# A change to a kernel

A Trainium2 kernel in raw Bass. Each change is traced through the code before it is run; then its result is given, and at the end why.

## The inputs

From the reference program:

~~~python
kernel_name = 'mk_xattn_ffn_d1_seqx_r4_d2e700'
~~~

The reference program's inputs, by name, type and shape:

~~~text
x: float32 [4, 512, 256]
ctx_1024: float32 [4, 64, 256]
L0_xattn_Wq: float32 [256, 256]
L0_xattn_bq: float32 [256]
L0_xattn_Wk: float32 [256, 256]
L0_xattn_bk: float32 [256]
L0_xattn_Wv: float32 [256, 256]
L0_xattn_bv: float32 [256]
L0_xattn_We: float32 [256, 256]
L0_xattn_be: float32 [256]
L0_ffn_router_w: float32 [256, 8]
L0_ffn_router_b: float32 [8]
L0_ffn_expert_up: float32 [8, 1024, 256]
L0_ffn_expert_down: float32 [8, 256, 1024]
~~~

## The kernel

This version passes the check below. Parts that the changes do not touch are left out, as marked.

~~~python
from contextlib import ExitStack
import concourse.bass as bass
from concourse import mybir
from concourse.alu_op_type import AluOpType as ALU
F32 = mybir.dt.float32
F32R = mybir.dt.float32r
BF16 = mybir.dt.bfloat16
I32 = mybir.dt.int32
U32 = mybir.dt.uint32
ACT = mybir.ActivationFunctionType
AX_X = mybir.AxisListType.X
P = 128
B, L, D = 4, 512, 256
S, H, HE = 64, 16, 16
NE, FF, TOPK = 8, 1024, 2
T = B * L
LT = L // P
NTOK = T // P
# ... lines 19 to 35 stand in the diff
NCONST = _at
EARLY = CONST["sel"][0]
def constants():
    import numpy as np
    c = np.zeros((P, NCONST), np.float32)
    p = np.arange(P)
    def part(name):
        a, b = CONST[name]
        return c[:, a:b]
# ... lines 45 to 51 left out
    for r in range(32):
        for j in range(8):
            sel[r, j] = (r % H) == 2 * j + p // S
        head = 8 * (r // 2 % 2) + 2 * (r // 4 % 4) + r % 2
        for k in range(KD):
            feat[r, k] = head == 8 * k + p // HE
# ... lines 58 to 67 stand in the diff
    part("expert")[:] = np.arange(NE)
    return c
def build(nc, x, ctx_t, ctx_t2, wq, wk, wv, we, bqk, bv, be, router_w, router_b, up, down, const, out, rows):
    with ExitStack() as ctx:
        def sb(name, shape, dt=F32):
            return ctx.enter_context(nc.sbuf_tensor(name, shape, dt))
        def ps(name, shape, dt=F32):
            return ctx.enter_context(nc.psum_tensor(name, shape, dt))
        def sem(name):
            return ctx.enter_context(nc.semaphore(name))
        cst = sb("cst", [P, NCONST])
        def c(name):
            a, b = CONST[name]
            return cst[:, a:b]
        sel_r = sb("sel_r", [P, 8, P], F32R)
        feat_r = sb("feat_r", [P, KD, P], F32R)
        zero_r = sb("zero_r", [P, P], F32R)
# ... lines 85 to 96 left out
        kT_h, kT_l = sb("kT_h", [P, KD, B * S]), sb("kT_l", [P, KD, B * S])
        v_all = sb("v_all", [P, B, D])
        xall = sb("xall", [P, NTOK, D])
        stat1 = sb("stat1", [P, NTOK, 6])
        mv1 = sb("mv1", [P, NTOK, 2])
        var1 = sb("var1", [P, NTOK])
# ... lines 103 to 110 stand in the diff
        nmxT = sb("nmxT", [P, L], F32R)
        prob = sb("prob", [P, 4, L])
        wraw = prob
        av = sb("av", [P, KD, L])
        den = sb("den", [P, L])
# ... lines 116 to 123 left out
        xr = sb("xr", [P, LT, XROW])
        x2T = sb("x2T", [P, LT, KD, P])
# ... lines 126 to 137 left out
        pk = sb("pk", [P, TOPK, LT, NE])
        rank = sb("rank", [P, TOPK * LT])
        cmp = sb("cmp", [P, TOPK * LT, COLS - 1])
        ltile, lrow, key, val = (sb(n, [P, TOPK * LT]) for n in ("ltile", "lrow", "key", "val"))
# ... lines 142 to 191 stand in the diff
            sem(n) for n in "v_nmh v_nml v_rden v_rdh v_rdl v_att v_at v_x1".split())
        v_stat2, v_var2, v_xn2, v_lg, v_pr, v_top, v_mk, v_msum = (
# ... lines 194 to 213 stand in the diff
            x_t = x.rearrange("(t p) d -> p t d", p=P)
            sp.dma_start(xall[:, 0:LT, :], x_t[:, 0:LT, :]).then_inc(d_x0, 16)
            sp.dma_start(cst[:, 0:EARLY], const[:, 0:EARLY]).then_inc(d_const, 16)
# ... lines 217 to 224 left out
            sp.dma_start(xall[:, LT:NTOK, :], x_t[:, LT:NTOK, :]).then_inc(d_x, 16)
            sp.dma_start(raw_w(2), rows_of(wv)).then_inc(d_v, 16)
            sp.dma_start(ctxT2[:, :, :, :].rearrange("p k b s -> p k (b s)"), rows_of(ctx_t2)).then_inc(d_v, 16)
            sp.dma_start(raw_w(3), rows_of(we)).then_inc(d_we, 16)
            sp.dma_start(cst[:, EARLY:NCONST], const[:, EARLY:NCONST]).then_inc(d_sel, 16)
            sp.wait_ge(g_rw, 1)
            sp.dma_start(rw[:, :, 0:NE], rows_of(router_w)).then_inc(d_w, 16)
# ... lines 232 to 243 stand in the diff
                sp.dma_start(raw01[:, 0, :], up[bass.ds(i, 1)].rearrange("a p n -> (a p) n")).then_inc(d_raw01, 16)
                sp.dma_start(raw01[:, 1, :], down[bass.ds(i, 1)].rearrange("a p n -> (a p) n")).then_inc(d_raw01, 16)
            def store(g):
                sp.wait_ge(v_x1, 2 * g + 2)
                sp.dma_start(out[bass.ds(g * L, L), :].rearrange("(t p) d -> p t d", p=P),
                             xall[:, bass.ds(g * LT, LT), :]).then_inc(d_x1, 16)
                sp.wait_ge(v_comb, g + 1)
                sp.dma_start(rows[bass.ds(g * L, L), :].rearrange("(t p) d -> p t d", p=P),
                             xr[:, :, :]).then_inc(d_rows, 16)
            load01(0)
            with sp.Fori(1, B) as i:
                load01(i)
                store(i - 1)
            store(B - 1)
# ... lines 258 to 264 stand in the diff
                    .then_inc(d_rawd, 16)
        @block.gpsimd
        def _(pool):
            g = nc.gpsimd
            g.memset(rw[:, :, :], 0.0).then_inc(g_rw, 1)
            g.memset(prime[:, 3:4], 0.0).then_inc(g_zero, 1)
# ... lines 271 to 276 stand in the diff
                pool.wait_ge(a_at, KD * b + 2)
                g.tensor_tensor(at_l[:, 1, :], av[:, 1, :], at_h[:, 1, :].bitcast(F32), ALU.subtract)\
                    .then_inc(g_at, 1)
# ... lines 280 to 323 left out
            pool.wait_ge(g_zero, 4)
            key_blocks(0)
            pool.wait_ge(d_w, 64)
            residual(0)
            value_blocks(0)
# ... lines 329 to 336 stand in the diff
                att_low(i - 1)
                halves_rstd2(i - 1)
                value_blocks(i)
                low01(i)
# ... lines 341 to 391 stand in the diff
            def attention_constants():
                act.wait_ge(d_const, 16)
                a.activation(upper_bf[:, :], c("upper"), ACT.Identity).then_inc(a_const, 1)
                a.activation(ones_bf[:, :], c("ones"), ACT.Identity).then_inc(a_const, 1)
                act.wait_ge(d_sel, 16)
# ... lines 397 to 502 left out
            rden_turn(B - 1)
            att_high(B - 1)
# ... lines 505 to 564 stand in the diff
            v.memset(seen[:, :], 0.0).then_inc(v_seen, 1)
            v.memset(seen_bf[:, :], 0.0).then_inc(v_seen, 1)
            def settle(n):
                v.memset(prime[:, n:n + 1], 0.0)
# ... lines 569 to 810 left out
            dve.wait_ge(p_fin, 1)
            v.tensor_scalar(slot[:, 0:NE * COLS], bankM[:, 0:NE * COLS], c("spare"), None, ALU.add)\
                .then_inc(v_slot, 1)
            v.tensor_scalar(slot[:, NE * COLS:MAPC], c("iota")[:, 0:32], 0.0, c("spare"), ALU.mult, ALU.add)\
                .then_inc(v_slot, 1)
            dve.wait_ge(v_done, 1)
# ... lines 817 to 926 stand in the diff
            ident = c("ident")
            def three(out_, left_h, left_l, right_h, right_l, first, last):
                mm(out_, left_h, right_h, start=first, stop=False)
                mm(out_, left_h, right_l, start=False, stop=False)
                return mm(out_, left_l, right_h, start=False, stop=last)
            def keys():
                pe.wait_ge(d_k, 48)
                for k in range(KD):
                    for d in range(KD):
                        last = mm(bankC[:, k, 0:B * S], wraw[:, 1, d * D + k * P:d * D + (k + 1) * P], ctxT[:, d, :],
                                  start=(d == 0), stop=(d == KD - 1))
                    last.then_inc(p_kv, 1)
            def values_of_two(n):
                pe.wait_ge(d_v, 32)
                for h in range(2):
                    for d in range(KD):
                        last = mm(bankA[:, n, h * D:(h + 1) * D], ctxT2[:, d, 2 * n + h, :],
                                  wraw[:, 2, d * D:(d + 1) * D], start=(d == 0), stop=(d == KD - 1))
                last.then_inc(p_kv, 1)
            def x_turn(b, n):
                if not (isinstance(b, int) and b == 0 and n == 0):
                    pe.wait_ge(v_xT, 2 * b + n)
                for t in range(2):
                    pe.wait_ge(v_xn, LT * b + 2 * n + t + 1)
                    for k in range(KD):
                        o = (t * KD + k) * P
                        last = nc.tensor.transpose(bankB1[:, o:o + P], xn[:, 2 * n + t, k * P:(k + 1) * P], ident)
                last.then_inc(p_xT, 1)
            def project_q(b):
# ... lines 956 to 958 left out
                for k in (1, 0):
# ... lines 960 to 962 left out
                    for d in range(KD):
                        last = three(bankB[k][:, :], wq_h[:, d, o], wq_l[:, d, o], xnT_h[:, d, :], xnT_l[:, d, :],
# ... lines 965 to 978 left out
            def max_turn(b):
                pe.wait_ge(v_nml, b + 1)
                for t in range(LT):
                    last = nc.tensor.transpose(bankC[:, 2, t * P:(t + 1) * P], nmx[:, t, :], ident)
# ... lines 983 to 1007 left out
            def den_turn(b):
                pe.wait_ge(a_den, b + 1)
                pe.wait_ge(a_av, KD * b + 1)
                for t in range(LT):
                    last = nc.tensor.transpose(bankA[:, 0, t * P:(t + 1) * P], den[:, t * P:(t + 1) * P], ident)
# ... lines 1013 to 1045 left out
            def logits(b):
                pe.wait_ge(v_x1, 2 * b + 2)
                for k in range(KD):
                    for t in range(LT):
                        pe.wait_ge(a_x2T, 2 * b + t // 2 + 1)
                        last = mm(bankB0[32 * t:32 * t + 32, 0:P], rw[:, k, :], x2T[:, t, k, :],
# ... lines 1052 to 1056 left out
            def positions(b, counts):
# ... lines 1058 to 1061 left out
                if last_batch:
                    everyone = counts[:, LT * NE:(LT + 1) * NE]
                    mm(everyone, ones_bf[:, :], seen_bf[:, :], start=True, stop=False, skip_group_check=True)
                    for t in range(LT):
                        mm(everyone, ones_bf[:, :], msum_bf[:, t, :], start=False, stop=(t == LT - 1),
                           skip_group_check=True)
# ... lines 1068 to 1074 left out
            def slots(b, half):
                for q in range(4 * half, 4 * half + 4):
                    pe.wait_ge(v_hot, 8 * b + q + 1)
                    pe.wait_ge(v_put, 8 * b + q + 1)
                    mm(bankM[:, 0:P], hot[:, q % 4, :], put[:, q % 4, :], start=False, stop=False,
                       skip_group_check=True).then_inc(p_map, 1)
# ... lines 1081 to 1138 left out
            pe.wait_ge(v_done, 1)
            slots(B - 1, 0)
# ... lines 1141 to 1215 stand in the diff
    from concourse.bass_utils import run_bass_kernel_spmd
    a = {k: np.asarray(v_) for k, v_ in inputs.items()}
    ctx_ = a["ctx_1024"]
    up = a["L0_ffn_expert_up"].transpose(0, 2, 1).reshape(2 * NE, P, FF)
    down = a["L0_ffn_expert_down"].transpose(0, 2, 1).reshape(NE, 2, 4, P, D).transpose(0, 1, 3, 2, 4)
# ... lines 1221 to 1237 left out
    rows = nc.dram_tensor("rows", (T + P, XROW), F32, kind="Internal").ap()
# ... lines 1239 to 1241 left out
~~~

## The check

Each version is built for the chip and then run in the instruction-level simulator with its race detector on. The run must end, and the outputs must be finite and agree with the reference within bounds. A version can fail by a data race, a semaphore race, a deadlock, NaN or inf, wrong values, a read of memory that it has not written, or a refusal by the build. The simulator fills memory that was never written with NaN and refuses most reads of bytes that still belong to an earlier tile.

## Change 1, to the kernel above

~~~diff
--- before.py
+++ after.py
@@ -19,17 +19,18 @@
 KD = D // P
 KF = FF // P
 MINT = 2
-NT = T * TOPK // P + MINT * (NE - TOPK)
-NTAB = NT + 3
 EPS = 1e-5
 SCALE = HE ** -0.5
 XROW = D + NE
 COLS = NTOK
 MAPC = NE * COLS + 32
+SPARE = NE * COLS
+UNITS = COLS // 2
+W2 = 2 * P
 _at = 0
 CONST = {}
 for _name, _n in (("ident", P), ("iota", P), ("upper", P), ("ones", P), ("head", 8), ("densel", 2 * 32),
-                  ("tile", 1), ("tile2", 1), ("step", COLS - 1), ("flip", NE), ("token", NTOK), ("spare", 1),
+                  ("step", COLS - 1), ("token", NTOK), ("spare", 1),
                   ("power", 16), ("expert", NE), ("sel", 8 * P), ("feat", KD * P)):
     CONST[_name] = (_at, _at + _n)
     _at += _n
@@ -58,10 +59,7 @@
     for k in range(2):
         for h in range(2):
             part("densel").reshape(P, 2, 32)[h * S:(h + 1) * S, k, 2 * k + h] = 1
-    part("tile")[:] = p[:, None]
-    part("tile2")[:] = p[:, None] - 2
     part("step")[:] = P * np.arange(1, COLS)
-    part("flip")[:] = [0] + [1 if e % 2 else -1 for e in range(1, NE)]
     part("token")[:] = P * np.arange(NTOK) + p[:, None] - T
     part("spare")[:] = T + p[:, None]
     part("power")[:] = -0.5
@@ -103,8 +101,9 @@
         rstd1 = sb("rstd1", [P, NTOK])
         xn = sb("xn", [P, LT, D])
         xnT_h, xnT_l = sb("xnT_h", [P, KD, L], F32R), sb("xnT_l", [P, KD, L], F32R)
-        q_h, q_l = sb("q_h", [P, KD, L], F32R), sb("q_l", [P, KD, L], F32R)
-        kbd_h, kbd_l = sb("kbd_h", [P, KD, 8, S], F32R), sb("kbd_l", [P, KD, 8, S], F32R)
+        qk_h, qk_l = sb("qk_h", [P, 2, KD, L], F32R), sb("qk_l", [P, 2, KD, L], F32R)
+        q_h, q_l = qk_h[:, 0, :, :], qk_l[:, 0, :, :]
+        kbd_h, kbd_l = (part[:, 1, :, :].rearrange("p k (h s) -> p k h s", h=8) for part in (qk_h, qk_l))
         vbd = sb("vbd", [P, 8, 32])
         nmax = sb("nmax", [P, LT, H])
         nmx = sb("nmx", [P, LT, P])
@@ -142,50 +141,40 @@
         hot = sb("hot", [P, 4, P], F32R)
         put = sb("put", [P, 4, P], F32R)
         slot = sb("slot", [P, MAPC], I32)
-        ntile, tend, tbeg = (sb(n, [P, NE]) for n in ("ntile", "tend", "tbeg"))
+        ntile, nunit, uend = (sb(n, [P, NE]) for n in ("ntile", "nunit", "uend"))
         big = sb("big", [P, NE, COLS - 1])
-        on = sb("on", [P, NE])
-        onb = sb("onb", [P, NE])
-        onf = sb("onf", [P, NE])
-        onf2 = sb("onf2", [P, NE])
-        te1, tb, tone, tsec, tlt, par2, tsp, traw, pair = (
-            sb(n, [P, 1]) for n in ("te1", "tb", "tone", "tsec", "tlt", "par2", "tsp", "traw", "pair"))
-        pack = sb("pack", [P, 8])
-        tab = sb("tab", [8, NTAB], I32)
-        w_i, tcol_i, split_i, te_i, tpar_i = (tab[i:i + 1, :] for i in range(5))
-        nt_i = tab[5:6, 0:1]
+        tab = sb("tab", [1, 2 * NE + 1], I32)
         raw01 = sb("raw01", [P, 2, 1024])
         up_w = sb("up_w", [P, 2, 2, KD, FF], F32R)
         dn_w = sb("dn_w", [P, 2, KF, 2, D], F32R)
         idx_g = sb("idx_g", [P, 2], I32)
-        idx_s = sb("idx_s", [P, 1], I32)
-        gate = sb("gate", [P, NTAB])
+        idx_s = sb("idx_s", [P, 2], I32)
+        gate = sb("gate", [P, 2, 2, NE])
         prime = sb("prime", [P, 14])
+        spot = sb("spot", [1, 10])
         raw = xall[:, :, :].rearrange("p t d -> p (t d)")
-        hbuf = raw01[:, 0, :]
-        y = x2T[:, 0, :, :].rearrange("p k l -> p (k l)")
-        osb = x2T[:, 1, :, :].rearrange("p k l -> p (k l)")
-        xT_h, xT_l = xnT_h[:, 0, 0:D], xnT_l[:, 0, 0:D]
-        hT_h = q_h[:, :, :].rearrange("p k l -> p (k l)")
-        hT_l = q_l[:, :, :].rearrange("p k l -> p (k l)")
+        hbuf = raw01[:, :, :].rearrange("p a n -> p (a n)")
+        y = x2T[:, 0:2, :, :].rearrange("p t k l -> p t (k l)")
+        xT_h, xT_l = xnT_h[:, 0, :], xnT_l[:, 0, :]
+        hT_h, hT_l = (part[:, :, :, :].rearrange("p a k l -> p (a k l)") for part in (qk_h, qk_l))
         bankM = ps("bankM", [P, 512])
         bankA = ps("bankA", [P, 2, 512])
         bankB0 = ps("bankB0", [P, 512])
         bankB1 = ps("bankB1", [P, 512])
         bankC = ps("bankC", [P, 3, 512])
         bankB = [bankB0, bankB1]
-        d_const, d_sel, d_x0, d_x, d_zero = (sem(n) for n in ("d_const", "d_sel", "d_x0", "d_x", "d_zero"))
+        d_const, d_sel, d_x0, d_x = (sem(n) for n in ("d_const", "d_sel", "d_x0", "d_x"))
         d_k, d_q, d_v, d_we, d_w = (sem(n) for n in ("d_k", "d_q", "d_v", "d_we", "d_w"))
         d_x1, d_rows = sem("d_x1"), sem("d_rows")
         d_raw01, d_rawu, d_rawd = sem("d_raw01"), sem("d_rawu"), sem("d_rawd")
-        d_gather = [sem("d_gather0"), sem("d_gather1")]
+        d_gather = sem("d_gather")
         d_add = sem("d_add")
         a_const, a_wsplit, a_k, a_v, a_xT, a_q, a_nmT, a_exp = (
             sem(n) for n in "a_const a_wsplit a_k a_v a_xT a_q a_nmT a_exp".split())
         a_av, a_den, a_rdT, a_at, a_x2T, a_ex, a_lgT, a_w01 = (
             sem(n) for n in "a_av a_den a_rdT a_at a_x2T a_ex a_lgT a_w01".split())
-        a_fxT, a_fhT, a_gelu, a_osb, a_whi = (
-            sem(n) for n in "a_fxT a_fhT a_gelu a_osb a_whi".split())
+        a_fxT, a_gelu, a_y, a_whi = (
+            sem(n) for n in "a_fxT a_gelu a_y a_whi".split())
         v_wsplit, v_k, v_stat1, v_var1, v_xn, v_xT, v_q, v_max = (
             sem(n) for n in "v_wsplit v_k v_stat1 v_var1 v_xn v_xT v_q v_max".split())
         v_nmh, v_nml, v_rden, v_rdh, v_rdl, v_att, v_at, v_x1 = (
@@ -194,20 +183,36 @@
             sem(n) for n in "v_stat2 v_var2 v_xn2 v_lg v_pr v_top v_mk v_msum".split())
         v_seen, v_comb, v_mbf, v_mtot, v_pos, v_key, v_hot, v_put = (
             sem(n) for n in "v_seen v_comb v_mbf v_mtot v_pos v_key v_hot v_put".split())
-        v_pack, v_tab, v_slot, v_done, v_fxT, v_gate, v_fhT, v_y = (
-            sem(n) for n in "v_pack v_tab v_slot v_done v_fxT v_gate v_fhT v_y".split())
-        v_wlo, = (
-            sem(n) for n in "v_wlo".split())
+        v_tab, v_slot, v_done, v_fxT, v_gate, v_fhh, v_fhT, v_y0, v_si, v_wlo = (
+            sem(n) for n in "v_tab v_slot v_done v_fxT v_gate v_fhh v_fhT v_y0 v_si v_wlo".split())
         g_zero, g_kbd, g_vbd, g_rstd1, g_res, g_rstd2, g_rw, g_w01 = (
             sem(n) for n in "g_zero g_kbd g_vbd g_rstd1 g_res g_rstd2 g_rw g_w01".split())
-        g_gi, g_si, g_at, g_vb = (
-            sem(n) for n in "g_gi g_si g_at g_vb".split())
+        g_gi, g_at, g_vb = (
+            sem(n) for n in "g_gi g_at g_vb".split())
         p_kv, p_xT, p_q, p_s, p_nmT, p_sT, p_av, p_denT = (
             sem(n) for n in "p_kv p_xT p_q p_s p_nmT p_sT p_av p_denT".split())
         p_rdT, p_bc, p_proj, p_x2T, p_lg, p_pos, p_map, p_lgT = (
             sem(n) for n in "p_rdT p_bc p_proj p_x2T p_lg p_pos p_map p_lgT".split())
-        p_fin, p_tab, p_fxT, p_fhT, p_up, p_dn = (
-            sem(n) for n in "p_fin p_tab p_fxT p_fhT p_up p_dn".split())
+        p_fin, p_fxT, p_up, p_dn = (
+            sem(n) for n in "p_fin p_fxT p_up p_dn".split())
+        def tiles_of(eng, e):
+            return eng.value_load(tab[0:1, bass.ds(e, 1)], min_val=MINT, max_val=COLS)
+        def units_before(eng, e):
+            return 0 if isinstance(e, int) and e == 0 else \
+                eng.value_load(tab[0:1, bass.ds(NE + e, 1)], min_val=1, max_val=NE * UNITS)
+        def every_expert(eng, expert):
+            expert(0, 0, None)
+            with eng.Fori(0, NE // 2 - 1) as i:
+                expert(2 * i + 1, 1, 0)
+                expert(2 * i + 2, 0, 1)
+            expert(NE - 1, 1, None)
+        def later_units(eng, tiles, pair, single):
+            with eng.Fori(1, UNITS) as u:
+                with eng.If(tiles > 2 * u):
+                    with eng.If(tiles > 2 * u + 1):
+                        pair(u)
+                    with eng.Else():
+                        single(u)
         block = ctx.enter_context(nc.Block())
         @block.sync
         def _(sp):
@@ -232,12 +237,6 @@
             sp.dma_start(bv_b[:, :], bv.rearrange("(a n) -> a n", a=1).broadcast_to([P, D])).then_inc(d_w, 16)
             sp.dma_start(be_b[:, :], be.rearrange("(a n) -> a n", a=1).broadcast_to([P, D])).then_inc(d_w, 16)
             sp.dma_start(rb[:, :], router_b.rearrange("(a n) -> a n", a=1).broadcast_to([P, NE])).then_inc(d_w, 16)
-            sp.wait_ge(g_zero, 2)
-            zeros = zero_r[:, :].bitcast(F32)
-            zeros_d = zeros.rearrange("p (a n) -> p a n", a=1).broadcast_to([P, KD, P])
-            sp.dma_start(rows[T:T + P, 0:D].rearrange("p (a n) -> p a n", a=KD), zeros_d).then_inc(d_zero, 16)
-            sp.dma_start(rows[T:T + P, D:XROW], zeros[:, 0:NE]).then_inc(d_zero, 16)
-            sp.dma_start(out[T:T + P, :].rearrange("p (a n) -> p a n", a=KD), zeros_d).then_inc(d_zero, 16)
             def load01(i):
                 if not (isinstance(i, int) and i == 0):
                     sp.wait_ge(g_w01, 2 * i)
@@ -258,7 +257,7 @@
             sp.wait_ge(d_x1, 16 * B)
             for e in range(2, NE):
                 if e > 2:
-                    sp.wait_ge(v_wlo, 8 + 4 * (e - 2))
+                    sp.wait_ge(v_wlo, 16 + 8 * (e - 2))
                 sp.dma_start(raw[:, 0:2048].rearrange("p (h n) -> p h n", h=2), up[2 * e:2 * e + 2].rearrange("h p n -> p h n"))\
                     .then_inc(d_rawu, 16)
                 sp.dma_start(raw[:, 2048:4096].rearrange("p (h n) -> p h n", h=2), down[2 * e:2 * e + 2].rearrange("h p n -> p h n"))\
@@ -271,6 +270,12 @@
             g.memset(zero_r[:, :].bitcast(F32), 0.0).then_inc(g_zero, 1)
             g.memset(nmx[:, :, :], 0.0).then_inc(g_zero, 1)
             g.memset(rdm[:, :, :], 0.0).then_inc(g_zero, 1)
+            pool.wait_ge(g_zero, 2)
+            zeros = zero_r[:, :].bitcast(F32)
+            zeros_d = zeros.rearrange("p (a n) -> p a n", a=1).broadcast_to([P, KD, P])
+            g.dma_start(rows[T:T + P, 0:D].rearrange("p (a n) -> p a n", a=KD), zeros_d).then_inc(d_add, 16)
+            g.dma_start(rows[T:T + P, D:XROW], zeros[:, 0:NE]).then_inc(d_add, 16)
+            g.dma_start(out[T:T + P, :].rearrange("p (a n) -> p a n", a=KD), zeros_d).then_inc(d_add, 16)
             def rstd(out_, var_, n):
                 return g.tensor_tensor(out_, var_, c("power")[:, 0:n], ALU.pow)
             def att_low(b):
@@ -329,8 +334,8 @@
             pool.wait_ge(v_var1, 2)
             rstd(rstd1[:, LT:NTOK], var1[:, LT:NTOK], NTOK - LT).then_inc(g_rstd1, 1)
             low01(0)
-            def settle():
-                g.tensor_tensor(prime[0:1, 2:3], prime[0:1, 3:4], prime[0:1, 3:4], ALU.add)
+            def settle(n):
+                g.tensor_tensor(spot[0:1, n:n + 1], prime[0:1, 3:4], prime[0:1, 3:4], ALU.add)
             with pool.Fori(1, B) as i:
                 key_blocks(i)
                 residual(i)
@@ -341,51 +346,46 @@
             halves_rstd2(B - 1)
             pool.wait_ge(v_slot, 2)
             pool.wait_ge(d_rows, 16 * B)
-            pool.wait_ge(d_zero, 48)
+            pool.wait_ge(d_add, 48)
             pool.wait_ge(d_x1, 16 * B)
-            def gather(t, ring, nth, col=None):
-                if col is None:
-                    col = pool.value_load(tcol_i[:, bass.ds(t, 1)], min_val=0, max_val=MAPC - 1)
-                if not (isinstance(t, int) and t < 2):
-                    pool.wait_ge(d_gather[ring], 16 * nth)
-                g.tensor_copy(idx_g[:, ring:ring + 1], slot[:, bass.ds(col, 1)]).then_inc(g_gi, 1)
-                pool.wait_ge(g_gi, t + 1)
-                if not (isinstance(t, int) and t < 2):
-                    pool.wait_ge(p_fxT, t - 1)
-                    pool.wait_ge(v_gate, t - 1)
-                settle()
-                g.indirect_dma_start(xr[:, ring, :], None, rows, bass.IndirectOffsetOnAxis(idx_g[:, ring:ring + 1], 0),
-                                     bounds_check=T + P - 1).then_inc(d_gather[ring], 16)
-            def add(t):
-                col = pool.value_load(tcol_i[:, bass.ds(t, 1)], min_val=0, max_val=MAPC - 1)
-                if not (isinstance(t, int) and t == 0):
-                    pool.wait_ge(d_add, 16 * t)
-                g.tensor_copy(idx_s[:, :], slot[:, bass.ds(col, 1)]).then_inc(g_si, 1)
-                pool.wait_ge(g_si, t + 1)
-                pool.wait_ge(v_y, t + 1)
-                settle()
-                g.indirect_dma_start(out, bass.IndirectOffsetOnAxis(idx_s[:, 0:1], 0), y, None,
-                                     bounds_check=T + P - 1, compute_op=ALU.add).then_inc(d_add, 16)
-            gather(0, 0, 0, col=0)
-            gather(1, 1, 0, col=1)
+            def gather(n, col):
+                first = isinstance(n, int) and n == 0
+                if not first:
+                    pool.wait_ge(d_gather, 32 * n)
+                    settle(2)
+                g.tensor_copy(idx_g[:, :], slot[:, bass.ds(col, 2)]).then_inc(g_gi, 1)
+                pool.wait_ge(g_gi, n + 1)
+                if not first:
+                    pool.wait_ge(p_fxT, n)
+                    pool.wait_ge(v_gate, n)
+                settle(4)
+                for t in range(2):
+                    g.indirect_dma_start(xr[:, t, :], None, rows, bass.IndirectOffsetOnAxis(idx_g[:, t:t + 1], 0),
+                                         bounds_check=T + P - 1).then_inc(d_gather, 16)
+            def add(n):
+                pool.wait_ge(v_si, n)
+                pool.wait_ge(d_add, 32 * n + 16)
+                for t in range(2):
+                    pool.wait_ge(a_y, 2 * n + 1 + t)
+                    settle(8 + t)
+                    g.indirect_dma_start(out, bass.IndirectOffsetOnAxis(idx_s[:, t:t + 1], 0), y[:, t, :], None,
+                                         bounds_check=T + P - 1, compute_op=ALU.add).then_inc(d_add, 16)
+            gather(0, 0)
             pool.wait_ge(v_tab, 1)
-            nt = pool.value_load(nt_i, min_val=MINT * NE, max_val=NT)
-            gather(2, 0, 1)
-            gather(3, 1, 1)
-            add(0)
-            with pool.Fori(1, NT // 2) as u:
-                t = 2 * u
-                with pool.If(nt > t):
-                    gather(t + 2, 0, u + 1)
-                    add(t - 1)
-                    with pool.If(nt > t + 1):
-                        gather(t + 3, 1, u + 1)
-                        add(t)
-                        with pool.If(nt < t + 3):
-                            add(t + 1)
-                    with pool.Else():
-                        add(t)
-            pool.wait_ge(d_add, 16 * nt)
+            def expert(e, buf, prep):
+                tiles, before = tiles_of(pool, e), units_before(pool, e)
+                def unit(u):
+                    gather(before + u, e * COLS + 2 * u)
+                    add(before + u)
+                if not (isinstance(e, int) and e == 0):
+                    unit(0)
+                later_units(pool, tiles, unit, unit)
+            every_expert(pool, expert)
+            units = units_before(pool, NE)
+            gather(units, SPARE)
+            add(units)
+            add(units + 1)
+            pool.wait_ge(d_add, 32 * units + 80)
         @block.scalar
         def _(act):
             a = nc.scalar
@@ -505,60 +505,61 @@
             x2_turn(B - 1)
             logit_copy(B - 1)
             router_exp(B - 1)
-            a.activation(prime[:, 0:1], c("ones")[:, 0:1], ACT.Gelu).then_inc(a_whi, 8)
-            def x_high_f(t):
-                act.wait_ge(p_fxT, t + 1)
-                a.activation(xT_h, bankA[:, 0, 0:D], ACT.Identity).then_inc(a_fxT, 1)
-            def h_high(t):
-                for n in range(2):
-                    act.wait_ge(p_fhT, 2 * t + n + 1)
-                    a.activation(hT_h[:, n * 512:(n + 1) * 512], bankB[n][:, :], ACT.Identity).then_inc(a_fhT, 1)
-            def gelu(t, n):
-                act.wait_ge(p_up, 2 * t + n + 1)
-                a.activation(hbuf[:, n * 512:(n + 1) * 512], bankC[:, n, :], ACT.Gelu).then_inc(a_gelu, 1)
-            def low_part(t):
-                act.wait_ge(p_dn, t + 1)
-                act.wait_ge(v_gate, t + 1)
-                a.activation(osb, bankC[:, 2, D:2 * D], ACT.Identity, scale=gate[:, bass.ds(t, 1)]).then_inc(a_osb, 1)
-            def weights_high(sp_e, other, nraw, half):
-                with act.If(sp_e > 1):
-                    act.wait_ge(d_rawd if half else d_rawu, 16 * nraw)
-                    for n in range(2):
-                        if half:
-                            a.activation(dn_w[:, bass.ds(other, 1), 4 * n:4 * n + 4, 0, :].rearrange("p a c n -> p (a c) n"),
-                                 raw[:, 2048 + n * 1024:2048 + (n + 1) * 1024].rearrange("p (c n) -> p c n", c=4), ACT.Identity)\
-                                     .then_inc(a_whi, 1)
-                        else:
-                            a.activation(up_w[:, 0, bass.ds(other, 1), n, :], raw[:, n * FF:(n + 1) * FF], ACT.Identity)\
-                                .then_inc(a_whi, 1)
+            act.wait_ge(v_y0, 1)
+            a.activation(prime[:, 0:1], c("ones")[:, 0:1], ACT.Gelu).then_inc(a_y, 4)
+            def x_high_f(n):
+                act.wait_ge(p_fxT, n + 1)
+                a.activation(xT_h, bankA[:, 0, :], ACT.Identity).then_inc(a_fxT, 1)
+            def weights_high(e, buf, pieces):
+                for q in pieces:
+                    act.wait_ge(d_rawd if q >= 4 else d_rawu, 16 * (e - 1))
+                    src = raw[:, q * 512:(q + 1) * 512]
+                    if q >= 4:
+                        a.activation(dn_w[:, buf, 2 * q - 8:2 * q - 6, 0, :], src.rearrange("p (c n) -> p c n", c=2),
+                                     ACT.Identity).then_inc(a_whi, 1)
+                    else:
+                        a.activation(up_w[:, 0, buf, q // 2, (q % 2) * 512:(q % 2 + 1) * 512], src, ACT.Identity)\
+                            .then_inc(a_whi, 1)
+            def gelu(n, b, inc):
+                act.wait_ge(p_up, 4 * n + inc * (b + 1))
+                a.activation(hbuf[:, b * 512:(b + 1) * 512], bankC[:, b % 3, :], ACT.Gelu).then_inc(a_gelu, inc)
             x_high_f(0)
-            gelu(0, 0)
-            x_high_f(1)
-            gelu(0, 1)
-            h_high(0)
             act.wait_ge(v_tab, 1)
-            nt = act.value_load(nt_i, min_val=MINT * NE, max_val=NT)
-            def tile(t):
-                gelu(t, 0)
-                x_high_f(t + 1)
-                gelu(t, 1)
-                split = act.value_load(split_i[:, bass.ds(t, 1)], min_val=2, max_val=127)
-                sp_e, other, nraw = split // 16, 1 - split % 2, split // 2 % 8
-                weights_high(sp_e, other, nraw, 0)
-                low_part(t - 1)
-                h_high(t)
-                weights_high(sp_e, other, nraw, 1)
-            tile(1)
-            with act.Fori(1, NT // 2) as u:
-                t = 2 * u
-                with act.If(nt > t):
-                    tile(t)
-                    with act.If(nt > t + 1):
-                        tile(t + 1)
-                        with act.If(nt < t + 3):
-                            low_part(t + 1)
-                    with act.Else():
-                        low_part(t)
+            def expert(e, buf, prep):
+                tiles, before = tiles_of(act, e), units_before(act, e)
+                def gate_of(n, t):
+                    return gate_flat[:, bass.ds((n % 2) * 2 * NE + t * NE + e, 1)]
+                def result(n, t, inc):
+                    act.wait_ge(p_dn, 2 * n + t + inc)
+                    act.wait_ge(v_gate, n + 1)
+                    act.wait_ge(d_add, 32 * n + 80)
+                    a.activation(y[:, t, :], bankB0[:, t * D:(t + 1) * D], ACT.Identity, scale=gate_of(n, t))\
+                        .then_inc(a_y, inc)
+                def pair(u, ahead=None):
+                    n = before + u
+                    gelu(n, 0, 1)
+                    gelu(n, 1, 1)
+                    if ahead is not None:
+                        weights_high(e + 1, ahead, (0,))
+                    gelu(n, 2, 1)
+                    if ahead is not None:
+                        weights_high(e + 1, ahead, (1,))
+                    gelu(n, 3, 1)
+                    x_high_f(n + 1)
+                    if ahead is not None:
+                        weights_high(e + 1, ahead, range(2, 8))
+                    result(n, 0, 1)
+                    result(n, 1, 1)
+                def single(u):
+                    n = before + u
+                    gelu(n, 0, 2)
+                    gelu(n, 1, 2)
+                    x_high_f(n + 1)
+                    result(n, 0, 2)
+                pair(0, prep)
+                later_units(act, tiles, pair, single)
+            gate_flat = gate[:, :, :, :].rearrange("p r t e -> p (r t e)")
+            every_expert(act, expert)
         @block.vector
         def _(dve):
             v = nc.vector
@@ -817,110 +818,79 @@
             v.tensor_reduce(ntile[:, :], big[:, :, :], AX_X, ALU.add).then_inc(v_done, 1)
             dve.wait_ge(v_done, 2)
             v.tensor_scalar(ntile[:, :], ntile[:, :], 1.0, float(MINT), ALU.add, ALU.max).then_inc(v_done, 1)
-            dve.wait_ge(v_done, 3)
-            v.tensor_tensor_scan(tend[:, :], c("ones")[:, 0:NE], ntile[:, :], 0.0, ALU.mult, ALU.add)\
+            v.tensor_reduce(nunit[:, :], big[:, :, 1:COLS - 1:2], AX_X, ALU.add).then_inc(v_done, 1)
+            dve.wait_ge(v_done, 4)
+            v.tensor_scalar(nunit[:, :], nunit[:, :], 1.0, None, ALU.add).then_inc(v_done, 1)
+            dve.wait_ge(v_done, 5)
+            v.tensor_tensor_scan(uend[:, :], c("ones")[:, 0:NE], nunit[:, :], 0.0, ALU.mult, ALU.add)\
                 .then_inc(v_done, 1)
-            dve.wait_ge(v_done, 4)
-            v.tensor_tensor(tbeg[:, :], tend[:, :], ntile[:, :], ALU.subtract).then_inc(v_done, 1)
-            dve.wait_ge(v_done, 5)
-            v.tensor_scalar(on[:, :], tbeg[:, :], c("tile"), None, ALU.is_le).then_inc(v_done, 1)
-            v.scalar_tensor_tensor(out=onb[:, :], in0=tbeg[:, :], scalar=c("tile"), in1=tbeg[:, :],
-                                   op0=ALU.is_le, op1=ALU.mult).then_inc(v_done, 1)
-            v.scalar_tensor_tensor(out=onf[:, :], in0=tbeg[:, :], scalar=c("tile"), in1=c("flip"),
-                                   op0=ALU.is_le, op1=ALU.mult).then_inc(v_done, 1)
-            v.scalar_tensor_tensor(out=onf2[:, :], in0=tbeg[:, :], scalar=c("tile2"), in1=c("flip"),
-                                   op0=ALU.is_le, op1=ALU.mult).then_inc(v_done, 1)
-            v.tensor_copy(pack[:, 5:8], tend[:, NE - 1:NE].broadcast_to([P, 3])).then_inc(v_done, 1)
-            dve.wait_ge(v_done, 9)
-            v.tensor_reduce(te1[:, :], on[:, :], AX_X, ALU.add).then_inc(v_done, 1)
-            v.tensor_reduce(tb[:, :], onb[:, :], AX_X, ALU.max).then_inc(v_done, 1)
-            v.tensor_reduce(pack[:, 4:5], onf[:, :], AX_X, ALU.add).then_inc(v_done, 1)
-            v.tensor_reduce(par2[:, :], onf2[:, :], AX_X, ALU.add).then_inc(v_done, 1)
-            dve.wait_ge(v_done, 12)
-            v.tensor_scalar(tone[:, :], tb[:, :], -1.0, c("tile"), ALU.mult, ALU.add).then_inc(v_done, 1)
-            v.tensor_scalar(tlt[:, :], te1[:, :], float(NE) - 0.5, None, ALU.is_lt).then_inc(v_done, 1)
-            v.tensor_scalar(pack[:, 3:4], te1[:, :], -1.0, None, ALU.add).then_inc(v_done, 1)
-            dve.wait_ge(v_done, 16)
-            v.tensor_scalar(tsec[:, :], tone[:, :], 1.0, tlt[:, :], ALU.is_equal, ALU.mult).then_inc(v_done, 1)
-            v.scalar_tensor_tensor(out=pair[:, :], in0=pack[:, 4:5], scalar=2.0, in1=par2[:, :],
-                                   op0=ALU.mult, op1=ALU.add).then_inc(v_done, 1)
-            dve.wait_ge(v_done, 17)
-            v.scalar_tensor_tensor(out=pack[:, 1:2], in0=pack[:, 3:4], scalar=float(COLS), in1=tone[:, :],
-                                   op0=ALU.mult, op1=ALU.add).then_inc(v_done, 1)
-            dve.wait_ge(v_done, 18)
-            v.tensor_tensor(tsp[:, :], te1[:, :], tsec[:, :], ALU.mult).then_inc(v_done, 1)
-            dve.wait_ge(v_done, 19)
-            v.scalar_tensor_tensor(out=pack[:, 0:1], in0=pack[:, 3:4], scalar=4.0, in1=pair[:, :],
-                                   op0=ALU.mult, op1=ALU.add).then_inc(v_done, 1)
-            dve.wait_ge(v_done, 21)
-            v.tensor_scalar(traw[:, :], tsp[:, :], -1.0, 1.0, ALU.add, ALU.max).then_inc(v_done, 1)
-            v.scalar_tensor_tensor(out=tsp[:, :], in0=tsp[:, :], scalar=16.0, in1=pack[:, 4:5],
-                                   op0=ALU.mult, op1=ALU.add).then_inc(v_done, 1)
-            dve.wait_ge(v_done, 24)
-            v.scalar_tensor_tensor(out=pack[:, 2:3], in0=traw[:, :], scalar=2.0, in1=tsp[:, :],
-                                   op0=ALU.mult, op1=ALU.add).then_inc(v_pack, 1)
-            dve.wait_ge(p_tab, 1)
-            v.tensor_copy(tab[:, :], bankA[0:8, 1, 0:NTAB]).then_inc(v_tab, 1)
-            def x_low_f(t, ring, nth):
-                e = 0 if isinstance(t, int) and t < MINT else dve.value_load(te_i[:, bass.ds(t, 1)], min_val=0, max_val=NE - 1)
-                dve.wait_ge(d_gather[ring], 16 * (nth + 1))
-                v.tensor_copy(gate[:, bass.ds(t, 1)], xr[:, ring, bass.ds(D + e, 1)]).then_inc(v_gate, 1)
-                dve.wait_ge(a_fxT, t + 1)
-                v.tensor_tensor(xT_l, bankA[:, 0, 0:D], xT_h.bitcast(F32), ALU.subtract).then_inc(v_fxT, 1)
-            def h_low(t):
-                for n in range(2):
-                    dve.wait_ge(a_fhT, 2 * t + n + 1)
-                    o = slice(n * 512, (n + 1) * 512)
-                    v.tensor_tensor(hT_l[:, o], bankB[n][:, :], hT_h[:, o].bitcast(F32), ALU.subtract)\
-                        .then_inc(v_fhT, 1)
-            def result(t):
-                dve.wait_ge(a_osb, t + 1)
-                if not (isinstance(t, int) and t == 0):
-                    dve.wait_ge(d_add, 16 * t)
-                v.scalar_tensor_tensor(out=y, in0=bankC[:, 2, 0:D], scalar=gate[:, bass.ds(t, 1)],
-                                           in1=osb, op0=ALU.mult, op1=ALU.add).then_inc(v_y, 1)
-            def weights_low(e, other, half):
-                with dve.If(e > 1):
-                    for n in range(2):
-                        dve.wait_ge(a_whi, 4 * e + 2 * half + n + 1)
-                        settle(10 + 2 * half + n)
-                        if half:
-                            dst = dn_w[:, bass.ds(other, 1), 4 * n:4 * n + 4, :, :].rearrange("p a c h n -> p (a c) h n")
-                            v.tensor_tensor(dst[:, :, 1, :],
-                                                raw[:, 2048 + n * 1024:2048 + (n + 1) * 1024]
-                                                .rearrange("p (c n) -> p c n", c=4),
-                                                dst[:, :, 0, :].bitcast(F32), ALU.subtract).then_inc(v_wlo, 1)
-                        else:
-                            v.tensor_tensor(up_w[:, 1, bass.ds(other, 1), n, :].rearrange("p a n -> p (a n)"),
-                                                raw[:, n * FF:(n + 1) * FF],
-                                                up_w[:, 0, bass.ds(other, 1), n, :].bitcast(F32)
-                                                .rearrange("p a n -> p (a n)"), ALU.subtract).then_inc(v_wlo, 1)
+            v.tensor_copy(tab[0:1, 0:NE], ntile[0:1, :]).then_inc(v_done, 1)
+            dve.wait_ge(v_done, 7)
+            v.tensor_copy(tab[0:1, NE + 1:2 * NE + 1], uend[0:1, :]).then_inc(v_tab, 1)
+            v.memset(y[:, :, :], 0.0).then_inc(v_y0, 1)
+            v.tensor_copy(idx_s[:, :], slot[:, SPARE:SPARE + 2]).then_inc(v_si, 1)
+            def x_low_f(n):
+                first = isinstance(n, int) and n == 0
+                dve.wait_ge(a_fxT, n + 1)
+                v.tensor_tensor(xT_l, bankA[:, 0, :], xT_h.bitcast(F32), ALU.subtract).then_inc(v_fxT, 1)
+                dve.wait_ge(d_gather, 32 * (n + 1))
+                if not first:
+                    dve.wait_ge(a_y, 2 * n + 2)
+                v.tensor_copy(gate_slot(n), xr[:, 0:2, D:XROW]).then_inc(v_gate, 1)
+            def gate_slot(n):
+                if isinstance(n, int):
+                    return gate[:, n % 2, :, :]
+                return gate[:, bass.ds(n % 2, 1), :, :].rearrange("p r t e -> p (r t) e")
+            def h_split(n, b, inc):
+                o = slice(b * 512, (b + 1) * 512)
+                dve.wait_ge(a_gelu, 4 * n + inc * (b + 1))
+                v.tensor_copy(hT_h[:, o], hbuf[:, o]).then_inc(v_fhh, inc)
+                dve.wait_ge(v_fhh, 4 * n + inc * (b + 1))
+                v.tensor_tensor(hT_l[:, o], hbuf[:, o], hT_h[:, o].bitcast(F32), ALU.subtract).then_inc(v_fhT, inc)
+            def weights_low(e, buf, pieces):
+                for q in pieces:
+                    dve.wait_ge(a_whi, 8 * (e - 2) + q + 1)
+                    src = raw[:, q * 512:(q + 1) * 512]
+                    if q >= 4:
+                        part = dn_w[:, buf, 2 * q - 8:2 * q - 6, :, :]
+                        v.tensor_tensor(part[:, :, 1, :], src.rearrange("p (c n) -> p c n", c=2),
+                                        part[:, :, 0, :].bitcast(F32), ALU.subtract).then_inc(v_wlo, 1)
+                    else:
+                        o = slice((q % 2) * 512, (q % 2 + 1) * 512)
+                        v.tensor_tensor(up_w[:, 1, buf, q // 2, o], src, up_w[:, 0, buf, q // 2, o].bitcast(F32),
+                                        ALU.subtract).then_inc(v_wlo, 1)
             dve.wait_ge(g_w01, 8)
-            v.memset(prime[:, 1:2], 0.0).then_inc(v_wlo, 8)
-            x_low_f(0, 0, 0)
-            x_low_f(1, 1, 0)
-            h_low(0)
+            v.memset(prime[:, 1:2], 0.0).then_inc(v_wlo, 16)
+            x_low_f(0)
             dve.wait_ge(v_tab, 1)
-            nt = dve.value_load(nt_i, min_val=MINT * NE, max_val=NT)
-            def tile(t, ring, nth):
-                x_low_f(t + 1, ring, nth)
-                split = dve.value_load(split_i[:, bass.ds(t, 1)], min_val=2, max_val=127)
-                sp_e, other = split // 16, 1 - split % 2
-                weights_low(sp_e, other, 0)
-                result(t - 1)
-                h_low(t)
-                weights_low(sp_e, other, 1)
-            tile(1, 0, 1)
-            with dve.Fori(1, NT // 2) as u:
-                t = 2 * u
-                with dve.If(nt > t):
-                    tile(t, 1, u)
-                    with dve.If(nt > t + 1):
-                        tile(t + 1, 0, u + 1)
-                        with dve.If(nt < t + 3):
-                            result(t + 1)
-                    with dve.Else():
-                        result(t)
+            def expert(e, buf, prep):
+                tiles, before = tiles_of(dve, e), units_before(dve, e)
+                def address(n, u):
+                    dve.wait_ge(d_add, 32 * n + 80)
+                    v.tensor_copy(idx_s[:, :], slot[:, bass.ds(e * COLS + 2 * u, 2)]).then_inc(v_si, 1)
+                def pair(u, ahead=None):
+                    n = before + u
+                    h_split(n, 0, 1)
+                    h_split(n, 1, 1)
+                    if ahead is not None:
+                        weights_low(e + 1, ahead, (0,))
+                    h_split(n, 2, 1)
+                    if ahead is not None:
+                        weights_low(e + 1, ahead, (1,))
+                    h_split(n, 3, 1)
+                    x_low_f(n + 1)
+                    if ahead is not None:
+                        weights_low(e + 1, ahead, range(2, 8))
+                    address(n, u)
+                def single(u):
+                    n = before + u
+                    h_split(n, 0, 2)
+                    h_split(n, 1, 2)
+                    x_low_f(n + 1)
+                    address(n, u)
+                pair(0, prep)
+                later_units(dve, tiles, pair, single)
+            every_expert(dve, expert)
         @block.tensor
         def _(pe):
             mm = nc.tensor.matmul
@@ -1141,75 +1111,66 @@
             slots(B - 1, 1)
             mm(bankM[:, 0:P], zero_r[:, :], zero_r[:, :], start=False, stop=True, skip_group_check=True)\
                 .then_inc(p_fin, 1)
-            def x_turn_f(t, ring, nth):
-                pe.wait_ge(d_gather[ring], 16 * (nth + 1))
+            def x_turn_f(n):
+                pe.wait_ge(d_gather, 32 * (n + 1))
                 for k in range(KD):
-                    last = nc.tensor.transpose(bankA[:, 0, k * P:(k + 1) * P], xr[:, ring, k * P:(k + 1) * P], ident)
+                    for t in range(2):
+                        o = k * W2 + t * P
+                        last = nc.tensor.transpose(bankA[:, 0, o:o + P], xr[:, t, k * P:(k + 1) * P], ident)
                 last.then_inc(p_fxT, 1)
-            def h_turn(t):
-                for n in range(2):
-                    pe.wait_ge(a_gelu, 2 * t + n + 1)
-                    for m in range(4):
-                        o = (4 * n + m) * P
-                        last = nc.tensor.transpose(bankB[n][:, m * P:(m + 1) * P], hbuf[:, o:o + P], ident)
-                    last.then_inc(p_fhT, 1)
-            def up_product(t, par):
-                pe.wait_ge(v_fxT, t + 1)
-                for n in range(2):
-                    o = slice(n * 512, (n + 1) * 512)
-                    for k in range(KD):
-                        x_o = slice(k * P, (k + 1) * P)
-                        last = three(bankC[:, n, :], xT_h[:, x_o], xT_l[:, x_o],
-                                     up_w[:, 0, bass.ds(par, 1), k, o].rearrange("p a n -> p (a n)"),
-                                     up_w[:, 1, bass.ds(par, 1), k, o].rearrange("p a n -> p (a n)"),
-                                     k == 0, k == KD - 1)
-                    last.then_inc(p_up, 1)
-            def down_product(t, par):
-                for m in range(KF):
-                    if m % 4 == 0:
-                        pe.wait_ge(v_fhT, 2 * t + m // 4 + 1)
-                    o = slice(m * P, (m + 1) * P)
-                    wd = dn_w[:, bass.ds(par, 1), m, :, :].rearrange("p a h n -> p (a h n)")
-                    mm(bankC[:, 2, :], hT_h[:, o], wd, start=(m == 0), stop=False)
-                    last = mm(bankC[:, 2, 0:D], hT_l[:, o], wd[:, 0:D], start=False, stop=(m == KF - 1))
-                last.then_inc(p_dn, 1)
-            pe.wait_ge(v_pack, 1)
-            nc.tensor.transpose(bankA[0:8, 1, 0:NTAB], pack[0:NTAB, :], ident[0:NTAB, 0:NTAB]).then_inc(p_tab, 1)
-            pe.wait_ge(v_wlo, 8)
-            x_turn_f(0, 0, 0)
-            up_product(0, 0)
-            x_turn_f(1, 1, 0)
-            h_turn(0)
-            up_product(1, 0)
+            def up_product(buf, m, out_, width):
+                for k in range(KD):
+                    o = slice(k * W2, k * W2 + width)
+                    w = slice(m * P, (m + 1) * P)
+                    last = three(out_, up_w[:, 0, buf, k, w], up_w[:, 1, buf, k, w], xT_h[:, o], xT_l[:, o],
+                                 k == 0, k == KD - 1)
+                return last
+            def down_product(buf, m, t, width):
+                h = slice(m * width + t * P, m * width + (t + 1) * P)
+                out_ = bankB0[:, t * D:(t + 1) * D]
+                mm(out_, hT_h[:, h], dn_w[:, buf, m, 0, :], start=(m == 0 and t == 0), stop=False, skip_group_check=True)
+                mm(out_, hT_h[:, h], dn_w[:, buf, m, 1, :], start=False, stop=False, skip_group_check=True)
+                return mm(out_, hT_l[:, h], dn_w[:, buf, m, 0, :], start=False, stop=(m == KF - 1), skip_group_check=True)
+            x_turn_f(0)
             pe.wait_ge(v_tab, 1)
-            nt = pe.value_load(nt_i, min_val=MINT * NE, max_val=NT)
-            def tile(t, ring, nth):
-                word = pe.value_load(w_i[:, bass.ds(t + 1, 1)], min_val=0, max_val=4 * NE - 1)
-                x_turn_f(t + 1, ring, nth)
-                down_product(t - 1, word % 2)
-                h_turn(t)
-                return word
-            def next_up(t, word):
-                pe.wait_ge(v_wlo, 4 * (word // 4) + 4)
-                up_product(t, word // 2 % 2)
-            def last_down(t):
-                par = pe.value_load(tpar_i[:, bass.ds(t, 1)], min_val=0, max_val=1)
-                down_product(t, par)
-            word = tile(1, 0, 1)
-            next_up(2, word)
-            with pe.Fori(1, NT // 2) as u:
-                t = 2 * u
-                with pe.If(nt > t):
-                    word = tile(t, 1, u)
-                    with pe.If(nt > t + 1):
-                        next_up(t + 1, word)
-                        word = tile(t + 1, 0, u + 1)
-                        with pe.If(nt > t + 2):
-                            next_up(t + 2, word)
-                        with pe.Else():
-                            last_down(t + 1)
-                    with pe.Else():
-                        last_down(t)
+            def expert(e, buf, prep):
+                tiles, before = tiles_of(pe, e), units_before(pe, e)
+                pe.wait_ge(v_wlo, 8 * e + 8)
+                def pair(u):
+                    n = before + u
+                    pe.wait_ge(v_fxT, n + 1)
+                    for m in range(KF):
+                        if m == 6:
+                            pe.wait_ge(a_gelu, 4 * n + 1)
+                        last = up_product(buf, m, bankC[:, m // 2 % 3, (m % 2) * W2:(m % 2 + 1) * W2], W2)
+                        if m % 2:
+                            last.then_inc(p_up, 1)
+                    x_turn_f(n + 1)
+                    pe.wait_ge(a_y, 2 * n + 4)
+                    for m in range(KF):
+                        if m % 2 == 0:
+                            pe.wait_ge(v_fhT, 4 * n + m // 2 + 1)
+                        for t in range(2):
+                            last = down_product(buf, m, t, W2)
+                            if m == KF - 1:
+                                last.then_inc(p_dn, 1)
+                def single(u):
+                    n = before + u
+                    pe.wait_ge(v_fxT, n + 1)
+                    for m in range(KF):
+                        last = up_product(buf, m, bankC[:, m // 4, (m % 4) * P:(m % 4 + 1) * P], P)
+                        if m % 4 == 3:
+                            last.then_inc(p_up, 2)
+                    x_turn_f(n + 1)
+                    pe.wait_ge(a_y, 2 * n + 4)
+                    for m in range(KF):
+                        if m % 4 == 0:
+                            pe.wait_ge(v_fhT, 4 * n + m // 2 + 2)
+                        last = down_product(buf, m, 0, P)
+                    last.then_inc(p_dn, 2)
+                pair(0)
+                later_units(pe, tiles, pair, single)
+            every_expert(pe, expert)
 def kernel(**inputs):
     import numpy as np
     import concourse.bacc as bacc
~~~

### Trace

1. The hunks, in order.
- Constants: `NT`, `NTAB`, `tile`, `tile2`, `flip` go; `SPARE` = 128, `UNITS` = 8, `W2` = 256 come.
- `q_*` and `kbd_*` become halves of `qk_h`, `qk_l`.
- `tab` is [1, 17]; `idx_s` [P, 2]; `gate` [P, 2, 2, 8]; `hbuf` and `hT_*` are 2048 wide; `y` holds two tiles; the semaphores are regrouped; loop helpers are added.
- The three zeroing DMAs move from SP to Pool and count on `d_add`; SP's `v_wlo` wait is rescaled.
- Pool: `settle(n)` writes `spot`; `gather` and `add` each issue two indirect DMAs.
- ScalarE: `gelu` from `bankC`, `result` from `bankB0` into `y`, weights in 8 pieces.
- VectorE: table, `h_split`, `gate_slot`, `address`.
- TensorE: up product into `bankC`, down product of two tiles into `bankB0`.

2. Shapes and table. `kbd` has 8 × 64 = 512 = L elements per k, so `qk_*` takes the same bytes as the four old tensors. `v_done` runs 2 (reduce), 3 (`ntile`), 4, 5 (`nunit`), 6 (scan), 7 (copy), and `wait_ge(v_done, 7)` precedes the `uend` copy. `big[:, :, 1:15:2]` picks the thresholds 256 to 1792, so `nunit` is `ntile` halved and rounded up. `tab[0, NE]` is never written, but `units_before` returns a literal 0 for e = 0 and the loops use e ≥ 1. Lines 569 to 810, which produce `big`, are left out.

3. Can the `d_add`, `a_y`, `v_si` chain stall? `d_add` starts at 48 and `add(m)` brings it to 48 + 32m, since no `add(0)` is issued.
- `add(1)` needs `v_si` 1, `d_add` 48, `a_y` 3 and 4. The spare-index copy and the priming `then_inc(a_y, 4)` supply these.
- `result(0, ·)` needs `d_add` 80, which is `add(1)`, and brings `a_y` to 5 and 6.
- `add(2)` needs `a_y` 5 and 6 and `v_si` 2 from `address(0)`.
- For n = 5, `add(5)` waits on 176, `a_y` 11 and 12, which is unit 3.
- At the end `add(units + 1)` gives 32·units + 80, the final wait.

`single` raises `a_y` by 2 at once, so the totals hold. Every DMA wait is on the full total issued so far.

4. Gathers and gates. `gather(n)` waits on `d_gather` 32n before rewriting `idx_g`, then on `p_fxT` n and `v_gate` n, the two readers of `xr`. `x_low_f(n)` rewrites gate slot n % 2 after `a_y` 2n + 2, the total after `result(n - 2)`, its last reader. `x_low_f(1)` needs 4, already primed. The extra `gather(units, SPARE)` feeds the last `x_turn_f`. This chain closes.

5. Weights. Experts 1 to 6 prepare 2 to 7. For expert 2, ScalarE waits on `d_rawu` 16 and VectorE on `a_whi` 1 to 8, and `v_wlo` goes from 16 to 24. TensorE waits on 8·2 + 8 = 24 and SP, for e = 3, on 16 + 8 = 24. For expert 7 the wait is 64 = 16 + 6·8. Is buffer 0 overwritten while expert 0 still reads it? The first piece follows `gelu(n, 0)`, whose `p_up` comes from a matmul issued after expert 0's last down product. The Trainium skill, TensorE page, states that matmuls complete in program order, which orders the overwrite. The removed `settle(10 + …)` carried no wait of its own.

6. `bankC`, `bankA`, `hbuf`. m = 0 to 5 fill banks 0, 1, 2, each signalled once both halves are written. m = 6 reuses bank 0 behind `a_gelu` 4n + 1. The next unit's up product follows `pe.wait_ge(v_fhT, 4n + 4)`, which implies that all four `gelu` and `h_split` calls are done. In `single` the waits are 4n + 2 and 4n + 4, matching `inc` = 2. `x_turn_f(n + 1)` follows `v_fxT` n + 1, and VectorE reads `bankA` only after `a_fxT`. The first `gelu` into `raw01` follows `v_wlo`, primed after `g_w01` 8. Each reuse has its wait.

7. Accumulation in `bankB0`. Only m = 0, t = 0 has `start=True`. It clears the bits of the whole bank, so t = 1 in columns 256 to 511 overwrites on its first matmul and accumulates afterwards. The next unit's write waits on `a_y` 2n + 4, the total after `result(n - 1)`. The sums are formed correctly.

8. Reading `bankB0`. `bankB0` is [P, 512] fp32, one 2 KiB bank, and both tiles live in it.
- TensorE at m = 7 issues three matmuls for t = 0, with `then_inc(p_dn, 1)` on the last, then three for t = 1 into `bankB0[:, 256:512]`, with a second increment.
- `result(0, 0, 1)` waits on `p_dn` 2·0 + 0 + 1 = 1 and reads `bankB0[:, 0:256]` on all 128 partitions.

Do the other waits place this read after the t = 1 matmuls? `v_gate` 1 comes from `x_low_f(0)`, `d_add` 80 from `add(1)`, and the earlier ScalarE waits are `p_up` 4 and `p_fxT` 2. All of these come before the down product. The Trainium skill, PSUM page, states that a TensorE write and a ScalarE read on the same bank and quadrant collide even at disjoint columns. The read and the last three matmuls are unordered in every `pair`, starting at n = 0.

9. The two scatters in `add`. The removed code waited on `d_add` 16t before each accumulating DMA. The new loop issues t = 0 and t = 1 with only `a_y` waits and a `settle` between them. Are the rows disjoint? In `add(1)`, `idx_s` is `slot[:, SPARE:SPARE + 2]`, and both columns are `iota · 0.0 + spare` = T + p. Both DMAs therefore read, add to and write `out[2048:2176]`. The Trainium skill, DMA page, states that sharing a queue does not order two DMAs and that an accumulating DMA must wait on the earlier one's semaphore. The added values are zeros and the rows are scratch, so the token rows keep their values. The accesses themselves remain unordered, independent of the routing.

10. Remaining places. The zeroing DMAs follow `pool.wait_ge(g_zero, 2)`, and `d_add` 48 is awaited before the first gather of spare rows. `y` is zeroed before `a_y` is primed through `v_y0`. After a `single`, the stale `y[:, 1, :]` goes to an empty slot column, that is to spare rows. GpSimd touches no PSUM, each VectorE instruction has at most one PSUM input, and the widths of the new matmuls are at most 256. SBUF use barely changes.

11. Weighing. The counts agree on the first, middle and last units, so neither a hang nor wrong token values follow from the printed lines. Two unordered pairs exist on every schedule and every input. The first met is the pair of accumulating scatters in `add(1)` onto the same spare rows of `out`. Close behind is the ScalarE read of `bankB0` at `p_dn` = 1 against the t = 1 matmuls in the same bank. Both belong to the same class, so the forecast is a data race.

Verdict before the run: it fails with a data race (chance of passing: 14 in 100).

### Result

The version failed with a data race.

~~~text
RaceCondition: Single-core race (core 0)
READ(out) without proper synchronization with prior op WRITE(out) that updates d_add to 64, but this READ only waited on d_add >= 48. Both are SDMA packets (numbered per (queue, engine) ring, over the whole run, in the order their producers registered them): prior is packet #7 on SWDGE queue 0 (qPoolDynamic) engine 0; current is packet #8 on SWDGE queue 0 (qPoolDynamic) engine 0: same ring (engine 0), but no packet from #7 up to (not including) #8 carries DMB, and a bit on the later packet itself orders nothing before it. Remedy: DMB on the earlier packet (or one between them) if the producer  [cut]
Prior Instruction I-344 :  PL DMACopy out=[dt.float32@out_set:[[256, 2176], [1, 256]]] in=[dt.float32@x2T_set:[[1024, 128], [1, 256]], dt.int32@idx_s_set:[[2, 128], [1, 1]], R[Pool_val_2175_342]] queue=qPoolDynamic mode=Copy oob_is_err=True cce_op=AluOpType.add single_packet=False ant_dge_precooked=False  update:S[d_add]+=16
Current Instruction I-351 :  PL DMACopy out=[dt.float32@out_set:[[256, 2176], [1, 256]]] in=[dt.float32@x2T_set+256:[[1024, 128], [1, 256]], dt.int32@idx_s_set+1:[[2, 128], [1, 1]], R[Pool_val_2175_349]] queue=qPoolDynamic mode=Copy oob_is_err=True cce_op=AluOpType.add single_packet=False ant_dge_precooked=False  update:S[d_add]+=16
~~~

## Trying a fix

Step 9 found it: in `add(1)`, I-344 brings `d_add` to 64, while I-351 waited only on 48. Each scatter needs its predecessor's full count. Step 8's early read of `bankB0` is likewise unordered against the t = 1 matmuls and needs `p_dn` at 2n + 2.

~~~diff
--- before.py
+++ after.py
@@ -365,6 +365,6 @@
             def add(n):
                 pool.wait_ge(v_si, n)
-                pool.wait_ge(d_add, 32 * n + 16)
                 for t in range(2):
+                    pool.wait_ge(d_add, 32 * n + 16 + 16 * t)
                     pool.wait_ge(a_y, 2 * n + 1 + t)
                     settle(8 + t)
@@ -531,5 +531,5 @@
                     return gate_flat[:, bass.ds((n % 2) * 2 * NE + t * NE + e, 1)]
                 def result(n, t, inc):
-                    act.wait_ge(p_dn, 2 * n + t + inc)
+                    act.wait_ge(p_dn, 2 * n + 2)
                     act.wait_ge(v_gate, n + 1)
                     act.wait_ge(d_add, 32 * n + 80)
~~~

In `add(1)` the scatters now wait on 48 and 64, and the pair ends at 80, so the waits on 32n + 80 and the final total stay right. Both kinds of unit bring `p_dn` to 2n + 2 without needing that unit's result, so neither new wait closes a cycle. No space or increment changes. The remaining risk is a later fault that the stop in `add(1)` hid, in the dynamic loops or the numerics; the recounted chains make passing likely. Chance of passing: 82 in 100.

The patched version failed with a data race.

~~~text
RaceCondition: Single-core race (core 0)
WRITE(spot) without proper synchronization with prior op WRITE(spot) which is Pool instruction #252, but this WRITE is only synchronized with Pool instructions through #248.
Prior Instruction I-1000 :  PL TensorTensor wait:S[a_y]>=R[Pool_tmp_997] out=[dt.float32@spot_set+8:[[10, 1], [1, 1]]] in=[dt.float32@prime_set+3:[[14, 1], [1, 1]], dt.float32@prime_set+3:[[14, 1], [1, 1]]] op=AluOpType.add 
Current Instruction I-1025 :  PL TensorTensor wait:S[a_y]>=R[Pool_tmp_1022] out=[dt.float32@spot_set+8:[[10, 1], [1, 1]]] in=[dt.float32@prime_set+3:[[14, 1], [1, 1]], dt.float32@prime_set+3:[[14, 1], [1, 1]]] op=AluOpType.add 
~~~

### A second try, on top of the first

The first fault is gone: the run is past `add(1)`, and a fault that it hid shows. Two `settle(8)` calls write `spot[0:1, 8:9]`: prior I-1000, Pool #252, and current I-1025, ordered only through #248. Counting back from #252 over a scatter-side settle, two gather DMAs and `settle(4)` gives #248 as the copy that increments `g_gi`. Each normal unit passes `pool.wait_ge(g_gi, n + 1)` between its adds, which covers the previous settles. The new tail calls `add(units)` and `add(units + 1)` with no gather between; the `d_add` waits count DMAs, not the settles. `settle(9)` repeats the slip. The last add has to write other bytes: the printed calls use columns 2, 4, 8 and 9 only, so 6 and 7 are free and no semaphore count changes.

~~~diff
--- before.py
+++ after.py
@@ -363,10 +363,10 @@
                     g.indirect_dma_start(xr[:, t, :], None, rows, bass.IndirectOffsetOnAxis(idx_g[:, t:t + 1], 0),
                                          bounds_check=T + P - 1).then_inc(d_gather, 16)
-            def add(n):
+            def add(n, at=8):
                 pool.wait_ge(v_si, n)
                 for t in range(2):
                     pool.wait_ge(d_add, 32 * n + 16 + 16 * t)
                     pool.wait_ge(a_y, 2 * n + 1 + t)
-                    settle(8 + t)
+                    settle(at + t)
                     g.indirect_dma_start(out, bass.IndirectOffsetOnAxis(idx_s[:, t:t + 1], 0), y[:, t, :], None,
                                          bounds_check=T + P - 1, compute_op=ALU.add).then_inc(d_add, 16)
@@ -385,5 +385,5 @@
             gather(units, SPARE)
             add(units)
-            add(units + 1)
+            add(units + 1, 6)
             pool.wait_ge(d_add, 32 * units + 80)
         @block.scalar
~~~

Only the last add writes columns 6 and 7, once each, so neither settle there meets an earlier write; every other add keeps 8 and 9 behind the `g_gi` wait of its own gather. `spot` has 10 columns, so space stays as it is, and all waits and totals are unchanged. The fault sat in the last Pool call, so little of the schedule is left to hide another. The numeric comparison at the end is the main remaining risk. Chance of passing: 87 in 100.

The patched version passed the check.

The run confirms the repaired kernel in the simulator (it was not run on a chip). The scatter waits and the `spot` columns cure the two reported faults. The second patch changes only which scratch bytes the last two settles write: it removes the overlap that the check reported, and no harm from that overlap shows in the printed lines. No run tested the `p_dn` hunk alone, so it is not proven; by the code it orders the `bankB0` read after all of the unit's matmuls. Given up are the overlap of the two scatters and that of the first `result` with the t = 1 matmuls. No further place to mend shows.

## Why change 1 failed

The rule of the first fault is the one step 9 takes from the Trainium skill, DMA page. Before the change, `pool.wait_ge(d_add, 16 * t)` stood ahead of every accumulating DMA after the first.

The second fault is a write after a write in `spot`. The check asks for a counted completion or an explicit drain between two Pool instructions that write the same bytes. The old kernel had one before every `settle`: each `add` made its own index copy and passed `pool.wait_ge(g_si, t + 1)`, in the tail as well. The change moved that copy to VectorE, which left `add(units + 1)` without a wait on any Pool compute instruction after the settles of `add(units)`.

On a chip an addend of the scatters could be lost, but in `add(1)` zeros go to spare rows, so harm to token rows is not shown (not run). Both `spot` writes store the same zero, and no printed line reads it. By the PSUM page, overlapping accesses to the shared bank raise a collision error, and the read mostly returns wrong data, near the edge of the overlap even without the error (not run).

The trace in hindsight. The forecast was right. Step 9 decided it, and step 11 ranked that pair first. One sentence of step 8 goes too far. No wait of TensorE places `add(1)`, and with it `d_add` 80, before the down product; `add(1)` only does not depend on that product, so the step's conclusion stands.

The trace missed the race in `spot`: step 1 lists `settle(n)` writing it, but no step asks what orders two such writes in the tail. The first try left it in place, and its run reported it.

No run reported step 8's bank conflict. The first run stopped at the second scatter of `add(1)`, whose completion `result(0, 0, 1)` needs for its wait on `d_add` 80, so it could not reach that read, and the later runs had the changed wait. The conflict stays not run. Step 2 rested on left-out lines for `big`, and step 10 for the contents of an empty slot column. The patched version keeps the totals of steps 3 to 6, which supports them in the simulator.

To carry over. When a loop begins to issue several accumulating indirect DMAs into one tensor, check that each waits for the previous one's full semaphore count, and work out whether their indices can name the same rows. When two results are packed into one PSUM bank, check that the first read waits for the last matmul of the two results into the quadrants of that bank that it reads, or that any later matmul into them waits for that read. When an instruction with its completion wait leaves an engine, check the prologue and the tail for scratch writes that this wait had kept in order.
